# A change to a kernel

A Trainium2 kernel in raw Bass. Each change is traced through the code before it is run; then its result is given, and at the end why.

## The inputs

From the reference program:

~~~python
kernel_name = 'mk_seq_postln_d2_jaxref_r8_3bbc88'
~~~

The reference program's inputs, by name, type and shape:

~~~text
L0_attn_x: float32 [4, 1024, 256]
L0_attn_slope_rate: float32 [16, 1, 1]
L0_attn_W_qkvu: float32 [1024, 256]
L0_attn_W_out: float32 [256, 256]
L0_ffn_w_gate_up: float32 [2048, 256]
L0_ffn_w_proj: float32 [256, 1024]
L1_attn_Wq: float32 [256, 256]
L1_attn_bq: float32 [256]
L1_attn_Wk: float32 [256, 256]
L1_attn_bk: float32 [256]
L1_attn_Wv: float32 [256, 256]
L1_attn_bv: float32 [256]
L1_attn_Wo: float32 [256, 256]
L1_attn_bo: float32 [256]
L1_ffn_W_fc: float32 [1024, 256]
L1_ffn_W_proj: float32 [256, 1024]
~~~

## The kernel

This version passes the check below. Parts that the changes do not touch are left out, as marked.

~~~python
from contextlib import ExitStack
import concourse.bass as bass
from concourse import mybir
F32 = mybir.dt.float32
BF16 = mybir.dt.bfloat16
F16 = mybir.dt.float16
I32 = mybir.dt.int32
ALU = mybir.AluOpType
ACT = mybir.ActivationFunctionType
AX_X = mybir.AxisListType.X
REDUCE_MAX = bass.bass_isa.ReduceOp.max
B, S, D = 4, 1024, 256
P = 128
KB = D // P
TB = S // P
NT = B * TB
H, HD = 16, 16
HP = 32
HU = 4
NU = H // HU
HB = P // HD
PARTS = 3
PAIRS = [(0, 0), (1, 0), (0, 1), (1, 1), (2, 0), (0, 2)]
KROWS = len(PAIRS) * HD
MROWS = PARTS
N = 512
MLP = 1024
MB = MLP // P
GRP = 4
GROUP = 64
Q_EPS, LN_EPS, ATTN_EPS, RMS_EPS = 1e-8, 1e-5, 1e-6, 1.1920928955078125e-07
SCORE_SCALE = HD ** -0.5
SAFE = 40.0
NORM_LIMIT = (SAFE / SCORE_SCALE) ** 2
C_ID, C_LAG, C_CAUSAL, C_STEP, C_HEAD, C_GRP, C_ONE = (i * P for i in range(7))
C_COS = 7 * P
C_SIN = C_COS + TB * HD
C_TAIL = C_SIN + TB * HD
C_ALL = C_TAIL + 1
class Counter:
    def __init__(self, sem):
        self.sem, self.count = sem, 0
class Queue:
    def __init__(self, own):
        self.own, self.items, self.seen = own, [], {}
    def wait(self, *marks):
        for mark in marks:
            if isinstance(mark, list):
                self.wait(*mark)
            elif mark is not None:
                counter, value = mark
                if self.seen.get(id(counter), 0) < value:
                    self.seen[id(counter)] = value
                    self.items.append(lambda e, s=counter.sem, v=value: e.wait_ge(s, v))
    def run(self, build):
        self.items.append(build)
    def step(self, build, by=1, counter=None):
        counter = counter or self.own
        counter.count += by
        self.items.append(lambda e: build(e).then_inc(counter.sem, by))
        return counter, counter.count
    def dma(self, counter, out, in_):
        return self.step(lambda e: e.dma_start(out, in_), 16, counter)
    def begin_if(self, own):
        self.outer = (self.items, self.own, dict(self.seen))
        self.items, self.own = [], own or self.own
    def end_if(self, read_flag):
        inner = self.items
        self.items, self.own, self.seen = self.outer
        def branch(e):
            with e.If(read_flag(e) == 0):
                for item in inner:
                    item(e)
        self.items.append(branch)
def program(nc, x_d, xT_d, slope_rows_d, slope_heads_d, w_qkvu_d, w_out_d, w_gu_d, w_proj0_d,
            w_qkv_d, b_qkv_d, w_o_d, b_o_d, w_fc_d, w_proj1_d, const_d, out_d):
    with ExitStack() as whole:
        def sem(name):
            return Counter(whole.enter_context(nc.semaphore(name)))
        PE, AC, VE, PO, SP = (Queue(sem(n)) for n in ("pe_done", "act_done", "dve_done", "pool_done", "sp_done"))
        engines = (PE, AC, VE, PO)
        names = {}
        def sb_in(scope):
            def sb(name, shape, dt):
                names[name] = names.get(name, 0) + 1
                name = name if names[name] == 1 else f"{name}_{names[name]}"
                return scope.enter_context(nc.sbuf_tensor(name, shape, dt))
            return sb
        sb = sb_in(whole)
# ... lines 90 to 98 left out
        std = sb("std", [P, 2, TB], F32)
        rstd = sb("rstd", [P, 2, TB], F32)
        no_shift = sb("no_shift_flag", [1, 1], I32)
        pairs = [whole.enter_context(nc.psum_tensor(f"psum{i}", [P, 2 * N], F32)) for i in range(4)]
        bank = [pairs[i // 2][:, i % 2 * N:(i % 2 + 1) * N] for i in range(8)]
        read = [[] for _ in range(8)]
        part_d = [nc.dram_tensor(f"parts_dram{i}", [B, 2 * KB, PARTS, P, S], BF16, kind="Internal").ap() for i in range(2)]
        shift_d = nc.dram_tensor("shifts", [B * NU, PARTS, HU * TB, P], BF16, kind="Internal").ap()
        s_const, s_raw, s_out = sem("const_in"), sem("raw_in"), sem("out")
        s_xT = [sem(f"xT_in{i}") for i in range(2)]
        s_w = [sem(f"weights_in{i}") for i in range(4)]
        s_x = [sem(f"x_in{i}") for i in range(B)]
        s_part = [sem(f"parts_out{i}") for i in range(4)]
        s_stack = [sem(f"stack_in{i}") for i in range(2)]
        g_pe, g_ve, g_in, g_out, g_sp = (sem(f"general_{n}") for n in ("pe", "dve", "stack_in", "shift_out", "shift_in"))
        def barrier(*extra):
            for q in (*engines, SP):
                q.wait(*[(e.own, e.own.count) for e in engines], *extra)
            for r in read:
                r.clear()
        def last_of(q):
            return q.own, q.own.count
        class Ring:
            def __init__(self, *banks):
                self.banks, self.n = banks, 0
            def take(self):
                b = self.banks[self.n % len(self.banks)]
                self.n += 1
                PE.wait(read[b])
                return b
        def matmul(out, lhsT, rhs, start, stop, last=False):
            def f(e):
                return e.matmul(out, lhsT, rhs, start=start, stop=stop, skip_group_check=True)
            return PE.step(f) if last else PE.run(f)
        def transpose(out, in_, last=False):
            n = in_.shape[0]
            def f(e):
                return e.transpose(out, in_, ident[0:n, 0:n])
            return PE.step(f) if last else PE.run(f)
        def act(out, in_, func, **k):
            return AC.step(lambda e: e.activation(out, in_, func, **k))
        def copy(q, out, in_):
            return act(out, in_, ACT.Copy) if q is AC else q.step(lambda e: e.tensor_copy(out, in_))
        def tt(q, out, a, b, op):
            return q.step(lambda e: e.tensor_tensor(out, a, b, op))
        def ts(q, out, a, s1, s2, op0, op1=None):
            if op1 is None:
                return q.step(lambda e: e.tensor_scalar(out, a, s1, s2, op0))
            return q.step(lambda e: e.tensor_scalar(out, a, s1, s2, op0, op1))
        def stt(out, a, s, b, op0, op1):
            return VE.step(lambda e: e.scalar_tensor_tensor(out=out, in0=a, scalar=s, in1=b, op0=op0, op1=op1))
        def fill(q, out, value):
            return q.step(lambda e: e.memset(out, value))
        def reciprocal(out, in_):
            return VE.step(lambda e: e.reciprocal(out, in_))
        ln_used = [None, None]
        def ln_stats(slot, i, t, summed):
            VE.wait(summed, ln_used[slot])
            m = VE.step(lambda e: e.bn_stats(stats[:, slot, i, :], x[:, t, :]))
            VE.wait(m)
            return VE.step(lambda e: e.bn_aggr(mv[:, slot, i, :], stats[:, slot, i, :]))
        def ln_finish(slot, t0, n):
            AC.wait(last_of(VE))
            m = act(std[:, slot, 0:n], mv[:, slot, 0:n, 1], ACT.Sqrt, bias=ln_eps[:, :], scale=1.0)
            VE.wait(m)
            m = reciprocal(rstd[:, slot, 0:n], std[:, slot, 0:n])
            VE.wait(m)
            done = [ts(VE, x[:, t0 + i, :], x[:, t0 + i, :], mv[:, slot, i, 0:1], rstd[:, slot, i:i + 1],
                       ALU.subtract, ALU.mult) for i in range(n)]
            ln_used[slot] = done[-1]
            return done
        m_const = SP.dma(s_const, const[:, :], const_d)
        for tile, value in ((ln_eps, LN_EPS), (attn_eps, ATTN_EPS), (rms_eps, RMS_EPS)):
            m_eps = fill(PO, tile[:, :], value)
        for q in engines:
            q.wait(m_const)
        AC.wait(m_eps)
        m_group_ones = copy(AC, group_ones[:, :], const[:, C_GRP:C_GRP + P])
        PE.wait(m_group_ones)
        def ternary(sb, jobs, ring, peak, measured):
            raw = sb("tq_raw", [P, N], F32)
            wb, mag, sign, scale, gate, hat = (sb(f"tq_{n}", [P, N], BF16) for n in ("wb", "mag", "sign", "scale", "gate", "hat"))
# ... lines 181 to 184 left out
            for src, dst, in_bf16 in jobs:
                for c in range(0, src.shape[1], N):
# ... lines 187 to 195 left out
                    m_sum = matmul(bank[p], group_ones[:, :], mag[:, :], True, True, last=True)
                    VE.wait(m_sum)
                    m_scale = ts(VE, scale[:, :], bank[p], 1.0 / GROUP, Q_EPS, ALU.mult, ALU.max)
                    read[p] = [m_scale]
# ... lines 200 to 208 left out
                    m_hat = tt(VE, hat[:, :], gate[:, :], scale[:, :], ALU.mult)
                    PO.wait(m_hat)
                    w, d = (wb, gate) if in_bf16 else (raw, diff)
                    m_diff = tt(PO, d[:, :], hat[:, :], w[:, :], ALU.subtract)
                    PO.wait(m_diff)
                    used = tt(PO, dst[:, c:c + N], w[:, :], d[:, :], ALU.add)
                    yield
        def split(out, src, rest, ready):
            AC.wait(ready)
            m_hi = copy(AC, out(0), src)
            VE.wait(m_hi)
            m_rest = tt(VE, rest, src, out(0), ALU.subtract)
            AC.wait(m_rest)
            m_mid = copy(AC, out(1), rest)
            PO.wait(m_mid)
            return m_rest, tt(PO, out(2), rest, out(1), ALU.subtract)
        def load_stacks(layer, u, slot, q_stack, k_stack, counter):
            b, unit = divmod(u, NU)
            half, row = unit // 2, (unit % 2) * HU * HD
            for r, (kp, qp) in enumerate(PAIRS):
                for stack, blk, part in ((q_stack, half, qp), (k_stack, KB + half, kp)):
                    src = part_d[layer][b, blk, part, row:row + HU * HD, :].rearrange("(h d) t -> d h t", d=HD)
                    mark = SP.dma(counter, stack[r * HD:(r + 1) * HD, slot], src)
            return mark
        def heads(ap):
            return ap.rearrange("p (h d) -> p h d", d=HD)
        def across(ap, n):
            return ap.unsqueeze(2).to_broadcast([P, ap.shape[1], n])
        def linear_attention(outer):
            C = GRP
            T = C * P
            SEGS = NT // C
# ... lines 241 to 244 left out
            with ExitStack() as scope:
                sb = sb_in(scope)
                xT = sb("xT", [P, 2, KB, T], F32)
# ... lines 248 to 256 left out
                qkT = sb("qkT", [P, 2, 2 * KB, T], F32)
                rest = sb("rest", [P, 2, T], F32)
                parts = sb("parts", [P, 2, PARTS, T], BF16)
                q_stack = sb("q_stack", [KROWS, KB, HB, T], BF16)
                k_stack = sb("k_stack", [KROWS, KB, HB, T], BF16)
                v_pad = sb("v_pad", [P, 2, C, H, HP], F32)
                u = sb("u", [P, 2, C, D], F32)
                k_dec = sb("k_dec", [P, 2, C, D], F32)
# ... lines 265 to 269 left out
                square = sb("square", [P, 2, C, HU * HD], F32)
# ... lines 271 to 273 left out
                def kv_at(s, c, half):
                    return kv_first[:, s % 3, half] if c == 0 else kv_next[:, s % 2, half, c - 1]
                def load_xT(s, freed):
                    SP.wait(freed)
                    return SP.dma(s_xT[s % 2], xT[:, s % 2], xT_d[:, s * T:(s + 1) * T].rearrange("(k p) t -> p k t", p=P))
# ... lines 279 to 288 left out
                m_zero = fill(PO, kv_first[:, :, :, :, :], 0.0)
                PE.wait(m_w, m_zero)
                AC.wait(m_zero)
                def decay_tables():
# ... lines 293 to 314 left out
                def turns(what):
                    count[what] += 1
                    return (count[what] - 1) % 2
# ... lines 318 to 335 left out
                def decay_queries(s, m_taken):
                    VE.wait(m_taken)
                    for half in range(KB):
                        q = qkT[:, s % 2, half, :].rearrange("p (c t) -> p c t", c=C)
                        m_qd[s] = tt(VE, q, q, q_decay[:, half, :].unsqueeze(1).to_broadcast([P, C, P]), ALU.mult)
# ... lines 341 to 385 left out
                def fetch(s, half):
                    b, t = divmod(s * T, S)
                    SP.wait(sent[s, half], sent[s, KB + half], stack_used[half])
                    for r, (kp, qp) in enumerate(PAIRS):
                        for stack, blk, part in ((q_stack, half, qp), (k_stack, KB + half, kp)):
                            src = part_d[0][b, blk, part, :, t:t + T].rearrange("(h d) t -> d h t", d=HD)
                            stack_in[s, half] = SP.dma(s_stack[half], stack[r * HD:(r + 1) * HD, half], src)
                def scores(s, unit, c):
                    half, i = unit // 2, turns("scored")
                    p = score_ring.take()
                    PE.wait(stack_in[s, half])
                    for j in range(HU):
                        h = unit % 2 * HU + j
                        m = matmul(bank[p][:, j * P:(j + 1) * P], k_stack[:, half, h, c * P:(c + 1) * P],
                                   q_stack[:, half, h, c * P:(c + 1) * P], True, True, last=j == HU - 1)
                    stack_used[half] = m
                    VE.wait(m, scored_used[i])
                    m = tt(VE, scored[:, i, :].rearrange("p (h t) -> p h t", h=HU), bank[p].rearrange("p (h t) -> p h t", h=HU),
                           decay[:, unit * HU:(unit + 1) * HU, :], ALU.mult)
                    read[p] = [m]
                    return i, m
# ... lines 407 to 442 left out
                def root(s):
                    z = s % 2
                    for unit in range(1, NU):
                        VE.wait(last_of(VE))
                        m = tt(VE, msq[:, z, 0, :], msq[:, z, 0, :], msq[:, z, unit, :], ALU.add)
                    AC.wait(m, inv_used[z])
                    msq_used[z] = m = act(inv[:, z, :], msq[:, z, 0, :], ACT.Sqrt, bias=attn_eps[:, :], scale=1.0 / D)
                    VE.wait(m)
                    m = reciprocal(inv[:, z, :], inv[:, z, :])
                    VE.wait(m, x_in[s * C // TB])
                gT_in = {}
                def turn_gated(s, i):
                    z, j = s % 2, turns("gT")
                    p = token_ring.take()
                    PE.wait(gated[s])
                    for k in range(KB):
                        m = transpose(bank[p][:, k * P:(k + 1) * P], u[:, z, i, k * P:(k + 1) * P], last=k == KB - 1)
                    u_used[z] = m
                    AC.wait(m, gT_used[j])
                    m = act(gT[:, j], bank[p][:, 0:D].rearrange("p (k t) -> p k t", k=KB), ACT.Copy)
                    read[p] = [m]
                    gT_in[s, i] = j, m
# ... lines 465 to 477 left out
                def projections(s):
                    taken = []
                    for blk in (0, KB, 1, KB + 1):
                        yield lambda blk=blk: taken.append(query_key(s, blk))
                    yield lambda: (value_gate(s, 0), decay_queries(s, taken))
                    for i in range(1, C):
                        yield lambda i=i: value_gate(s, i)
                    for c in range(0, C, 2):
                        yield lambda c=c: (states(s, c), states(s, c + 1))
                def outputs(s):
                    yield lambda: (root(s), turn_gated(s, 0))
                    for i in range(C):
                        yield lambda i=i: (i + 1 < C and turn_gated(s, i + 1), output(s, i))
                    yield lambda: ln_finish(s % 2, s * C, C)
# ... lines 492 to 536 left out
        def mlp(layer, w_in, w_proj16, gated, store):
            with ExitStack() as scope:
                sb = sb_in(scope)
                T = GRP * P
                w_proj = sb("w_proj", [P, MB, D], F32)
# ... lines 542 to 557 left out
                def turn(g):
                    s = g % 2
                    for i in range(0, GRP, 2):
                        p = turn_ring.take()
                        for n in range(2):
                            for k in range(KB):
                                m = transpose(bank[p][:, (k * 2 + n) * P:(k * 2 + n + 1) * P],
                                              x[:, g * GRP + i + n, k * P:(k + 1) * P], last=n == 1 and k == KB - 1)
                        hi, lo = (xT[:, s, part, :, i * P:(i + 2) * P] for part in range(2))
                        src = bank[p].rearrange("p (k t) -> p k t", k=KB)
                        AC.wait(m, xT_used[s])
                        m_hi = copy(AC, hi, src)
                        VE.wait(m_hi)
                        m_lo = tt(VE, lo, src, hi, ALU.subtract)
                        read[p] = [m_lo]
                    return m_lo
                def expand(g, m_x):
# ... lines 575 to 577 left out
                    for hb in range(MB):
# ... lines 579 to 609 left out
                        else:
                            AC.wait(square_used[c])
                            m = act(square[:, c, :], h, ACT.Square)
                            PO.wait(m, m_total)
                            square_used[c] = m_total = tt(PO, total[:, s, :], total[:, s, :], square[:, c, :], ALU.add)
                    xT_used[s] = last_of(PE)
                    hidden_in[s], total_in[s] = m_h, m_total
                def project(g):
                    s = g % 2
                    PE.wait(hidden_in[s], total_in[s])
                    p = sum_ring.take()
                    for n in range(GRP):
                        m = matmul(bank[p][:, n:n + 1], total[:, s, n * P:(n + 1) * P], const[:, C_ONE:C_ONE + 1],
                                   True, True, last=n == GRP - 1)
                    total_used[s] = m
                    AC.wait(m, root_used[s])
                    m = act(root[:, s, :], bank[p][:, 0:GRP], ACT.Sqrt, bias=rms_eps[:, :], scale=1.0 / MLP)
                    read[p] = [m]
                    VE.wait(m)
                    root_used[s] = m_inv = reciprocal(inv[:, s, :], root[:, s, :])
                    VE.wait(m_inv)
                    for n in range(GRP):
                        p = proj_ring.take()
                        for hb in range(MB):
                            m = matmul(bank[p][:, 0:D], hidden[:, s, hb, n * P:(n + 1) * P], w_proj[:, hb, :],
                                       hb == 0, hb == MB - 1, last=hb == MB - 1)
                        VE.wait(m)
                        xt = x[:, g * GRP + n, :]
                        m = stt(xt, bank[p][:, 0:D], inv[:, s, n:n + 1], xt, ALU.mult, ALU.add)
                        read[p] = [m]
                        ln_stats(s, n, g * GRP + n, m)
                    hidden_used[s] = last_of(PE)
                    done = ln_finish(s, g * GRP, GRP)
                    if store:
                        SP.wait(done[-1])
                        SP.dma(s_out, out_d[g * T:(g + 1) * T, :].rearrange("(n p) d -> p n d", p=P),
                               x[:, g * GRP:(g + 1) * GRP, :])
# ... lines 647 to 656 left out
        def softmax_attention(outer):
# ... lines 658 to 661 left out
            with ExitStack() as scope:
                sb = sb_in(scope)
                v_all = sb("v_all", [P, NT, H, HP], F32)
                w_o = sb("w_o", [P, KB, D], F32)
                SP.dma(s_w[3], w_o[:, :, :], w_o_d.rearrange("(k p) n -> p k n", p=P))
                m_ones = fill(PO, v_all[:, :, :, :], 1.0)
                with ExitStack() as inner:
                    m_w_o, m_norms, sent = rotary_projection(sb_in(inner), v_all, m_ones)
                    barrier(*sent)
                attend(sb, v_all, w_o, m_w_o, w_fc, w_proj, peak)
            return w_fc, w_proj, peak
        def rotary_projection(sb, v_all, m_ones):
            QK = 2 * D
            w_qkv = sb("w_qkv", [P, KB, 3 * D], F32)
            b_qkv = sb("b_qkv", [P, 3 * D], F32)
            b_o = sb("b_o", [P, D], F32)
            xT = sb("xT1", [P, 2, KB, P], F32)
            qk = sb("qk", [P, 2, QK], F32)
            by_cos = sb("by_cos", [P, 2, QK], F32)
            by_sin = sb("by_sin", [P, 2, QK], F32)
            rotated = sb("rotated", [P, 2, QK], F32)
            square = sb("square_qk", [P, 2, QK], F32)
            norm = sb("norm", [P, 2, 2 * H], F32)
            top = sb("top", [P, 2 * H], F32)
            top2 = sb("top2", [P, 2], F32)
            top_all = sb("top_all", [P, 2], F32)
            rest = sb("rest1", [P, 2, QK], F32)
            parts = sb("parts1", [P, 2, 2 * KB, PARTS, S], BF16)
            m_w = None
            SP.dma(s_w[3], b_qkv[:, :], b_qkv_d)
            SP.dma(s_w[3], b_o[:, :], b_o_d)
            m_w = SP.dma(s_w[3], w_qkv[:, :, :], w_qkv_d.rearrange("(k p) n -> p k n", p=P))
            for q in (PE, VE, PO):
                q.wait(m_w)
            m_top = fill(VE, top[:, :], 0.0)
            VE.wait(m_ones)
            x_ring, qk_ring, v_ring, turn_ring = Ring(0, 1), Ring(2, 3), Ring(4, 5), Ring(6, 7)
            xT_used, cos_used, rot_used, sq_used, rest_used = ([None] * 2 for _ in range(5))
            parts_sent = [None, None]
            sent = []
            def turn(t, m_rot):
                s, ps, i = t % 2, t // TB % 2, t % TB
                p = turn_ring.take()
                PE.wait(m_rot)
                for blk in range(2 * KB):
                    m = transpose(bank[p][:, blk * P:(blk + 1) * P], rotated[:, s, blk * P:(blk + 1) * P], last=blk == 2 * KB - 1)
                rot_used[s] = m
                if i == 0:
                    AC.wait(parts_sent[ps])
                    PO.wait(parts_sent[ps])
                VE.wait(rest_used[s])
                m_free, m_parts = split(lambda k: parts[:, ps, :, k, i * P:(i + 1) * P],
                                        bank[p].rearrange("p (b t) -> p b t", b=2 * KB),
                                        rest[:, s, :].rearrange("p (b t) -> p b t", b=2 * KB), m)
                read[p] = [m_free]
                rest_used[s] = m_parts
                if i == TB - 1:
                    SP.wait(m_parts)
                    for blk in range(2 * KB):
                        parts_sent[ps] = SP.dma(s_part[2 + ps], part_d[1][t // TB, blk].rearrange("c p t -> p c t"), parts[:, ps, blk])
                    sent.append(parts_sent[ps])
            m_rot = None
            for t in range(NT):
                s, i = t % 2, t % TB
                p = x_ring.take()
                for k in range(KB):
                    m = transpose(bank[p][:, k * P:(k + 1) * P], x[:, t, k * P:(k + 1) * P], last=k == KB - 1)
                PO.wait(m)
                m_bo = tt(PO, x[:, t, :], x[:, t, :], b_o[:, :], ALU.add)
                AC.wait(m, xT_used[s])
                m = act(xT[:, s], bank[p][:, 0:D].rearrange("p (k t) -> p k t", k=KB), ACT.Copy)
                read[p] = [m]
                PE.wait(m)
                p, pv = qk_ring.take(), v_ring.take()
                for k in range(KB):
                    m_qk = matmul(bank[p], xT[:, s, k, :], w_qkv[:, k, 0:QK], k == 0, k == KB - 1, last=k == KB - 1)
                for k in range(KB):
                    m_v = matmul(bank[pv][:, 0:D], xT[:, s, k, :], w_qkv[:, k, QK:3 * D], k == 0, k == KB - 1, last=k == KB - 1)
                xT_used[s] = m_v
                VE.wait(m_qk, cos_used[s])
                m = tt(VE, qk[:, s, :], bank[p], b_qkv[:, 0:QK], ALU.add)
                read[p] = [m]
                VE.wait(m_v)
                read[pv] = [tt(VE, v_all[:, t, :, 0:HD], heads(bank[pv][:, 0:D]), heads(b_qkv[:, QK:3 * D]), ALU.add)]
                PO.wait(m)
                VE.wait(m)
                def table(col, a, n):
                    return const[:, col + i * HD + a:col + i * HD + a + n].unsqueeze(1).to_broadcast([P, 2 * H, n])
                m_cos = tt(PO, heads(by_cos[:, s, :]), heads(qk[:, s, :]), table(C_COS, 0, HD), ALU.mult)
                half = HD // 2
                for a, c in ((0, half), (half, 0)):
                    m = tt(VE, heads(by_sin[:, s, :])[:, :, a:a + half], heads(qk[:, s, :])[:, :, c:c + half],
                           table(C_SIN, a, half), ALU.mult)
                VE.wait(m, m_cos, rot_used[s], sq_used[s])
                new_rot = cos_used[s] = tt(VE, rotated[:, s, :], by_cos[:, s, :], by_sin[:, s, :], ALU.add)
                PO.wait(new_rot)
                AC.wait(new_rot, last_of(VE))
                sq_used[s] = m = act(square[:, s, :], rotated[:, s, :], ACT.Square)
                if t:
                    turn(t - 1, m_rot)
                m_rot = new_rot
                VE.wait(m)
                m = VE.step(lambda e, s=s: e.tensor_reduce(norm[:, s, :], heads(square[:, s, :]), AX_X, ALU.add))
                VE.wait(m, m_top)
                m_top = tt(VE, top[:, :], top[:, :], norm[:, s, :], ALU.max)
                AC.wait(m)
            turn(NT - 1, m_rot)
            VE.wait(m_top)
            m = VE.step(lambda e: e.tensor_reduce(top2[:, :], top[:, :].rearrange("p (a h) -> p a h", a=2), AX_X, ALU.max))
            PO.wait(m)
            m = PO.step(lambda e: e.partition_all_reduce(top_all[:, :], top2[:, :], P, REDUCE_MAX))
            VE.wait(m)
            m = tt(VE, top2[0:1, 0:1], top_all[0:1, 0:1], top_all[0:1, 1:2], ALU.mult)
            VE.wait(m)
            m = ts(VE, no_shift[:, :], top2[0:1, 0:1], NORM_LIMIT, None, ALU.is_le)
            return m_w, m, sent
        def attend(sb, v_all, w_o, m_w_o, w_fc, w_proj, peak):
            ROWS = KROWS + MROWS
            q_stack = sb("q_stack1", [ROWS, 2, HU, S], BF16)
            k_stack = sb("k_stack1", [ROWS, 2, HU, S], BF16)
            prob = sb("prob", [P, 4, 2 * N], F32)
            oT = sb("oT1", [P, 2, S], F32)
            attended = sb("attended", [P, 2, TB, D], F32)
            recip = sb("recip", [P, 2, 4 * HU], F32)
            aT = sb("aT", [P, 2, KB, P], F32)
            row_max = sb("row_max", [P, HU * TB], F32)
            shift = sb("shift", [HU * TB, PARTS, P], BF16)
            shift_rest = sb("shift_rest", [HU * TB, P], F32)
            m = fill(VE, q_stack[KROWS:ROWS, :, :, :], 0.0)
            m_rows = fill(VE, k_stack[KROWS:ROWS, :, :, :], 1.0)
            flags = {}
            def flag_of(e):
                if id(e) not in flags:
                    flags[id(e)] = e.value_load(no_shift[0:1, 0:1], min_val=0, max_val=1)
                return flags[id(e)]
            PE.wait(m_rows)
            SP.wait(m_rows)
            PE.begin_if(g_pe)
            VE.begin_if(g_ve)
            SP.begin_if(None)
            slot_free = {}
            for u in range(B * NU):
                SP.wait(slot_free.get("pe"))
                m_in = load_stacks(1, u, 0, q_stack, k_stack, g_in)
                PE.wait(m_in)
                for n in range(HU * TB):
                    j, i = divmod(n, TB)
                    r = n % 3
                    PE.wait(slot_free.get(r))
                    for a in range(2):
                        m = matmul(pairs[r][:, a * N:(a + 1) * N], q_stack[0:KROWS, 0, j, i * P:(i + 1) * P],
                                   k_stack[0:KROWS, 0, j, a * N:(a + 1) * N], True, True, last=a == 1)
                    VE.wait(m, slot_free.get("turned"))
                    slot_free[r] = VE.step(lambda e, n=n, r=r: e.reduce_max(row_max[:, n:n + 1], pairs[r][:, :], AX_X))
                slot_free["pe"] = m
                VE.wait(slot_free[r])
                m = ts(VE, row_max[:, :], row_max[:, :], -1.0, None, ALU.mult)
                PE.wait(m)
                turned = bank[6][0:HU * TB, 0:P]
                slot_free["turned"] = m = transpose(turned, row_max[:, :], last=True)
                VE.wait(m, slot_free.get("out"))
                m = VE.step(lambda e: e.tensor_copy(shift[:, 0, :], turned))
                VE.wait(m)
# ... lines 825 to 829 left out
                PE.wait(m)
                SP.wait(m)
                slot_free["out"] = SP.dma(g_out, shift_d[u].rearrange("c r p -> r c p"), shift[:, :, :])
            SP.wait(slot_free["out"])
            for q in (PE, VE, SP):
                q.end_if(flag_of)
            turn_ring = Ring(6, 7)
            quantize = ternary(sb, [(w_fc_d, w_fc, False), (w_proj1_d, w_proj, False)], Ring(6, 7), peak, w_fc)
            steps = [(u, th, kb) for u in range(B * NU) for th in range(2) for kb in range(TB)]
            slot_used, prob_used, exp_done = [None] * 2, [None] * 4, {}
            score_read = [None, None]
            oT_used, att_used, aT_used = [None] * 2, [None] * 2, [None] * 2
            stack_in, evacuated = {}, {}
            later = []
            def fetch(u):
                s = u % 2
                SP.wait(slot_used[s])
                SP.begin_if(None)
                SP.wait(SP.dma(g_sp, q_stack[KROWS:ROWS, s].rearrange("c h t -> c (h t)"), shift_d[u].rearrange("c r p -> c (r p)")))
                SP.end_if(flag_of)
                stack_in[u] = load_stacks(1, u, s, q_stack, k_stack, s_stack[s])
            def scores(n):
                u, th, kb = steps[n]
                s = u % 2
                PE.wait(stack_in[u])
                for pair in range(2):
                    buf = n % 2 * 2 + pair
                    PE.wait(score_read[pair])
                    for a in range(2):
                        j = pair * 2 + a
                        m = matmul(pairs[pair][:, a * N:(a + 1) * N], k_stack[:, s, j, kb * P:(kb + 1) * P],
                                   q_stack[:, s, j, th * N:(th + 1) * N], True, True, last=a == 1)
                    AC.wait(m, prob_used[buf])
                    score_read[pair] = exp_done[buf] = act(prob[:, buf, :], pairs[pair][:, :], ACT.Exp, scale=SCORE_SCALE)
                slot_used[s] = m
            def weigh(n):
# ... lines 866 to 868 left out
                if kb == 0:
                    PE.wait(read[p])
                for j in range(HU):
                    buf = n % 2 * 2 + j // 2
# ... lines 873 to 904 left out
            def turn_out(b, i, m_att):
                p = turn_ring.take()
                PE.wait(m_att)
                for k in range(KB):
                    m = transpose(bank[p][:, k * P:(k + 1) * P], attended[:, b % 2, i, k * P:(k + 1) * P], last=k == KB - 1)
                att_used[b % 2] = m
                VE.wait(m, aT_used[i % 2])
                m = copy(VE, aT[:, i % 2], bank[p][:, 0:D].rearrange("p (k t) -> p k t", k=KB))
                read[p] = [m]
                turned_out[i] = m
            def project(b, i):
                p = turn_ring.take()
                PE.wait(turned_out[i])
                for k in range(KB):
                    m = matmul(bank[p][:, 0:D], aT[:, i % 2, k, :], w_o[:, k, :], k == 0, k == KB - 1, last=k == KB - 1)
                aT_used[i % 2] = m
                VE.wait(m)
                xt = x[:, b * TB + i, :]
                m = tt(VE, xt, bank[p][:, 0:D], xt, ALU.add)
                read[p] = [m]
                ln_stats(b % 2, i, b * TB + i, m)
            PE.wait(m_w_o)
            fetch(0)
            fetch(1)
            scores(0)
            for n, (u, th, kb) in enumerate(steps):
                if n + 1 < len(steps):
# ... lines 932 to 954 left out
            def _(e, queue=queue):
                for item in queue.items:
                    item(e)
# ... lines 958 to 977 left out
def kernel(**inputs):
# ... lines 979 to 982 left out
    def rows(w):
        return w.reshape(-1, P, w.shape[1]).transpose(1, 0, 2).reshape(P, -1)
    x = a["L0_attn_x"].reshape(NT * P, D)
    slope = a["L0_attn_slope_rate"].reshape(H)
    arrays = {
        "x": x,
        "xT": x.T,
        "slope_rows": np.tile(slope, (P, 1)),
# ... lines 991 to 993 left out
        "w_gu": rows(a["L0_ffn_w_gate_up"].T),
        "w_proj0": rows(a["L0_ffn_w_proj"].T),
        "w_qkv": np.concatenate([a["L1_attn_Wq"].T, a["L1_attn_Wk"].T, a["L1_attn_Wv"].T], 1),
        "b_qkv": np.tile(np.concatenate([a["L1_attn_bq"], a["L1_attn_bk"], a["L1_attn_bv"]]), (P, 1)),
        "w_o": a["L1_attn_Wo"].T,
        "b_o": np.tile(a["L1_attn_bo"], (P, 1)),
        "w_fc": rows(a["L1_ffn_W_fc"].T),
# ... lines 1001 to 1005 left out
    args = [nc.dram_tensor(k, v.shape, mybir.dt.from_np(v.dtype), kind="ExternalInput").ap() for k, v in arrays.items()]
    out = nc.dram_tensor("out", (NT * P, D), F32, kind="ExternalOutput").ap()
# ... lines 1008 to 1011 left out
~~~

## The check

Each version is built for the chip and then run in the instruction-level simulator with its race detector on. The run must end, and the outputs must be finite and agree with the reference within bounds. A version can fail by a data race, a semaphore race, a deadlock, NaN or inf, wrong values, a read of memory that it has not written, or a refusal by the build. The simulator fills memory that was never written with NaN and refuses most reads of bytes that still belong to an earlier tile.

## Change 1, to the kernel above

~~~diff
--- before.py
+++ after.py
@@ -73,7 +73,7 @@
                     item(e)
         self.items.append(branch)
 def program(nc, x_d, xT_d, slope_rows_d, slope_heads_d, w_qkvu_d, w_out_d, w_gu_d, w_proj0_d,
-            w_qkv_d, b_qkv_d, w_o_d, b_o_d, w_fc_d, w_proj1_d, const_d, out_d):
+            w_qkv_d, b_qk_d, b_v_d, w_o_d, b_o_d, w_fc_d, w_proj1_d, const_d, out_d):
     with ExitStack() as whole:
         def sem(name):
             return Counter(whole.enter_context(nc.semaphore(name)))
@@ -99,6 +99,8 @@
         std = sb("std", [P, 2, TB], F32)
         rstd = sb("rstd", [P, 2, TB], F32)
         no_shift = sb("no_shift_flag", [1, 1], I32)
+        q_stacks = sb("q_stacks", [KROWS + MROWS, 2 * HU * S], BF16)
+        k_stacks = sb("k_stacks", [KROWS + MROWS, 2 * HU * S], BF16)
         pairs = [whole.enter_context(nc.psum_tensor(f"psum{i}", [P, 2 * N], F32)) for i in range(4)]
         bank = [pairs[i // 2][:, i % 2 * N:(i % 2 + 1) * N] for i in range(8)]
         read = [[] for _ in range(8)]
@@ -170,6 +172,10 @@
         m_const = SP.dma(s_const, const[:, :], const_d)
         for tile, value in ((ln_eps, LN_EPS), (attn_eps, ATTN_EPS), (rms_eps, RMS_EPS)):
             m_eps = fill(PO, tile[:, :], value)
+        for stacks, value in ((q_stacks, 0.0), (k_stacks, 1.0)):
+            PO.wait(last_of(PO))
+            fill(PO, stacks[KROWS:, :], value)
+        PO.wait(last_of(PO))
         for q in engines:
             q.wait(m_const)
         AC.wait(m_eps)
@@ -257,8 +263,7 @@
                 qkT = sb("qkT", [P, 2, 2 * KB, T], F32)
                 rest = sb("rest", [P, 2, T], F32)
                 parts = sb("parts", [P, 2, PARTS, T], BF16)
-                q_stack = sb("q_stack", [KROWS, KB, HB, T], BF16)
-                k_stack = sb("k_stack", [KROWS, KB, HB, T], BF16)
+                q_stack, k_stack = (a[0:KROWS, :].rearrange("p (k h t) -> p k h t", k=KB, h=HB) for a in (q_stacks, k_stacks))
                 v_pad = sb("v_pad", [P, 2, C, H, HP], F32)
                 u = sb("u", [P, 2, C, D], F32)
                 k_dec = sb("k_dec", [P, 2, C, D], F32)
@@ -663,17 +668,23 @@
                 sb = sb_in(scope)
                 v_all = sb("v_all", [P, NT, H, HP], F32)
                 w_o = sb("w_o", [P, KB, D], F32)
+                b_v = sb("b_v", [P, KB], F32)
                 SP.dma(s_w[3], w_o[:, :, :], w_o_d.rearrange("(k p) n -> p k n", p=P))
+                SP.dma(s_w[3], b_v[:, :], b_v_d)
                 m_ones = fill(PO, v_all[:, :, :, :], 1.0)
+                q_stack, k_stack = (a[:, :].rearrange("p (s h t) -> p s h t", s=2, h=HU) for a in (q_stacks, k_stacks))
                 with ExitStack() as inner:
-                    m_w_o, m_norms, sent = rotary_projection(sb_in(inner), v_all, m_ones)
-                    barrier(*sent)
-                attend(sb, v_all, w_o, m_w_o, w_fc, w_proj, peak)
+                    m_w, stack_in, parts_sent = rotary_projection(sb_in(inner), v_all, m_ones, q_stack, k_stack)
+                    barrier(*parts_sent)
+                PE.wait(m_w)
+                VE.wait(m_w)
+                attend(sb, v_all, w_o, b_v, w_fc, w_proj, peak, q_stack, k_stack, stack_in)
             return w_fc, w_proj, peak
-        def rotary_projection(sb, v_all, m_ones):
+        def rotary_projection(sb, v_all, m_ones, q_stack, k_stack):
             QK = 2 * D
+            T = GRP * P
             w_qkv = sb("w_qkv", [P, KB, 3 * D], F32)
-            b_qkv = sb("b_qkv", [P, 3 * D], F32)
+            b_qk = sb("b_qk", [P, QK], F32)
             b_o = sb("b_o", [P, D], F32)
             xT = sb("xT1", [P, 2, KB, P], F32)
             qk = sb("qk", [P, 2, QK], F32)
@@ -686,64 +697,41 @@
             top2 = sb("top2", [P, 2], F32)
             top_all = sb("top_all", [P, 2], F32)
             rest = sb("rest1", [P, 2, QK], F32)
-            parts = sb("parts1", [P, 2, 2 * KB, PARTS, S], BF16)
-            m_w = None
-            SP.dma(s_w[3], b_qkv[:, :], b_qkv_d)
+            parts = sb("parts1", [P, 2, 2 * KB, PARTS, T], BF16)
+            SP.dma(s_w[3], b_qk[:, :], b_qk_d)
             SP.dma(s_w[3], b_o[:, :], b_o_d)
             m_w = SP.dma(s_w[3], w_qkv[:, :, :], w_qkv_d.rearrange("(k p) n -> p k n", p=P))
+            m_top = fill(VE, top[:, :], 0.0)
             for q in (PE, VE, PO):
                 q.wait(m_w)
-            m_top = fill(VE, top[:, :], 0.0)
-            VE.wait(m_ones)
+            AC.wait(m_ones)
             x_ring, qk_ring, v_ring, turn_ring = Ring(0, 1), Ring(2, 3), Ring(4, 5), Ring(6, 7)
-            xT_used, cos_used, rot_used, sq_used, rest_used = ([None] * 2 for _ in range(5))
-            parts_sent = [None, None]
-            sent = []
-            def turn(t, m_rot):
-                s, ps, i = t % 2, t // TB % 2, t % TB
-                p = turn_ring.take()
-                PE.wait(m_rot)
-                for blk in range(2 * KB):
-                    m = transpose(bank[p][:, blk * P:(blk + 1) * P], rotated[:, s, blk * P:(blk + 1) * P], last=blk == 2 * KB - 1)
-                rot_used[s] = m
-                if i == 0:
-                    AC.wait(parts_sent[ps])
-                    PO.wait(parts_sent[ps])
-                VE.wait(rest_used[s])
-                m_free, m_parts = split(lambda k: parts[:, ps, :, k, i * P:(i + 1) * P],
-                                        bank[p].rearrange("p (b t) -> p b t", b=2 * KB),
-                                        rest[:, s, :].rearrange("p (b t) -> p b t", b=2 * KB), m)
-                read[p] = [m_free]
-                rest_used[s] = m_parts
-                if i == TB - 1:
-                    SP.wait(m_parts)
-                    for blk in range(2 * KB):
-                        parts_sent[ps] = SP.dma(s_part[2 + ps], part_d[1][t // TB, blk].rearrange("c p t -> p c t"), parts[:, ps, blk])
-                    sent.append(parts_sent[ps])
-            m_rot = None
-            for t in range(NT):
-                s, i = t % 2, t % TB
+            xT_used, qk_used, rot_used, sq_used, norm_used, rest_used, parts_sent = ([None] * 2 for _ in range(7))
+            xT_in, m_sum, m_rot, m_sq, stack_in = {}, {}, {}, {}, {}
+            def turn_x(t):
                 p = x_ring.take()
                 for k in range(KB):
                     m = transpose(bank[p][:, k * P:(k + 1) * P], x[:, t, k * P:(k + 1) * P], last=k == KB - 1)
+                AC.wait(m, xT_used[t % 2])
+                xT_in[t] = act(xT[:, t % 2], bank[p][:, 0:D].rearrange("p (k t) -> p k t", k=KB), ACT.Copy)
+                read[p] = [xT_in[t]]
                 PO.wait(m)
-                m_bo = tt(PO, x[:, t, :], x[:, t, :], b_o[:, :], ALU.add)
-                AC.wait(m, xT_used[s])
-                m = act(xT[:, s], bank[p][:, 0:D].rearrange("p (k t) -> p k t", k=KB), ACT.Copy)
-                read[p] = [m]
-                PE.wait(m)
+                tt(PO, x[:, t, :], x[:, t, :], b_o[:, :], ALU.add)
+            def project(t):
+                s, i = t % 2, t % TB
+                PE.wait(xT_in[t])
                 p, pv = qk_ring.take(), v_ring.take()
                 for k in range(KB):
                     m_qk = matmul(bank[p], xT[:, s, k, :], w_qkv[:, k, 0:QK], k == 0, k == KB - 1, last=k == KB - 1)
                 for k in range(KB):
                     m_v = matmul(bank[pv][:, 0:D], xT[:, s, k, :], w_qkv[:, k, QK:3 * D], k == 0, k == KB - 1, last=k == KB - 1)
                 xT_used[s] = m_v
-                VE.wait(m_qk, cos_used[s])
-                m = tt(VE, qk[:, s, :], bank[p], b_qkv[:, 0:QK], ALU.add)
+                VE.wait(m_qk, qk_used[s])
+                m = tt(VE, qk[:, s, :], bank[p], b_qk[:, :], ALU.add)
                 read[p] = [m]
-                VE.wait(m_v)
-                read[pv] = [tt(VE, v_all[:, t, :, 0:HD], heads(bank[pv][:, 0:D]), heads(b_qkv[:, QK:3 * D]), ALU.add)]
-                PO.wait(m)
+                AC.wait(m_v)
+                read[pv] = [act(v_all[:, t, :, 0:HD], heads(bank[pv][:, 0:D]), ACT.Copy)]
+                PO.wait(m, m_rot.get(t - 2))
                 VE.wait(m)
                 def table(col, a, n):
                     return const[:, col + i * HD + a:col + i * HD + a + n].unsqueeze(1).to_broadcast([P, 2 * H, n])
@@ -752,20 +740,68 @@
                 for a, c in ((0, half), (half, 0)):
                     m = tt(VE, heads(by_sin[:, s, :])[:, :, a:a + half], heads(qk[:, s, :])[:, :, c:c + half],
                            table(C_SIN, a, half), ALU.mult)
-                VE.wait(m, m_cos, rot_used[s], sq_used[s])
-                new_rot = cos_used[s] = tt(VE, rotated[:, s, :], by_cos[:, s, :], by_sin[:, s, :], ALU.add)
-                PO.wait(new_rot)
-                AC.wait(new_rot, last_of(VE))
-                sq_used[s] = m = act(square[:, s, :], rotated[:, s, :], ACT.Square)
-                if t:
-                    turn(t - 1, m_rot)
-                m_rot = new_rot
-                VE.wait(m)
-                m = VE.step(lambda e, s=s: e.tensor_reduce(norm[:, s, :], heads(square[:, s, :]), AX_X, ALU.add))
+                qk_used[s] = m_cos
+                m_sum[t] = [m, m_cos]
+            def rotate(t):
+                s = t % 2
+                VE.wait(m_sum[t], rot_used[s])
+                m_rot[t] = tt(VE, rotated[:, s, :], by_cos[:, s, :], by_sin[:, s, :], ALU.add)
+            def square_norms(t):
+                s = t % 2
+                AC.wait(m_rot[t], sq_used[s])
+                m_sq[t] = act(square[:, s, :], rotated[:, s, :], ACT.Square)
+            def measure(t):
+                nonlocal m_top
+                s = t % 2
+                VE.wait(m_sq[t], norm_used[s])
+                sq_used[s] = m = VE.step(lambda e: e.tensor_reduce(norm[:, s, :], heads(square[:, s, :]), AX_X, ALU.add))
                 VE.wait(m, m_top)
-                m_top = tt(VE, top[:, :], top[:, :], norm[:, s, :], ALU.max)
-                AC.wait(m)
-            turn(NT - 1, m_rot)
+                norm_used[s] = m_top = tt(VE, top[:, :], top[:, :], norm[:, s, :], ALU.max)
+            def turn_qk(t):
+                s, ps, i = t % 2, t // GRP % 2, t % GRP
+                p = turn_ring.take()
+                PE.wait(m_rot[t])
+                for blk in range(2 * KB):
+                    m = transpose(bank[p][:, blk * P:(blk + 1) * P], rotated[:, s, blk * P:(blk + 1) * P], last=blk == 2 * KB - 1)
+                rot_used[s] = [m, m_sq.get(t)]
+                hi, mid, lo = (parts[:, ps, :, k, i * P:(i + 1) * P] for k in range(PARTS))
+                src = bank[p].rearrange("p (b t) -> p b t", b=2 * KB)
+                r = rest[:, s, :].rearrange("p (b t) -> p b t", b=2 * KB)
+                AC.wait(m, parts_sent[ps])
+                m = copy(AC, hi, src)
+                VE.wait(m, rest_used[s])
+                m = tt(VE, r, src, hi, ALU.subtract)
+                read[p] = [m]
+                def finish():
+                    AC.wait(m)
+                    m_mid = copy(AC, mid, r)
+                    PO.wait(m_mid, parts_sent[ps])
+                    rest_used[s] = m_lo = tt(PO, lo, r, mid, ALU.subtract)
+                    if i == GRP - 1:
+                        b, t0 = divmod((t - i) * P, S)
+                        SP.wait(m_lo)
+                        for blk in range(2 * KB):
+                            parts_sent[ps] = SP.dma(s_part[2 + ps], part_d[1][b, blk, :, :, t0:t0 + T].rearrange("c p t -> p c t"), parts[:, ps, blk])
+                        if t == TB - 1:
+                            SP.wait(*parts_sent)
+                            for u in range(2):
+                                stack_in[u] = load_stacks(1, u, u, q_stack, k_stack, s_stack[u])
+                return finish
+            turn_x(0)
+            for t in range(NT + 2):
+                finish = turn_qk(t - 2) if t >= 2 else None
+                if t + 1 < NT:
+                    turn_x(t + 1)
+                if t < NT:
+                    project(t)
+                if 0 <= t - 1 < NT:
+                    rotate(t - 1)
+                if finish:
+                    finish()
+                if 0 <= t - 1 < NT:
+                    square_norms(t - 1)
+                if t >= 2:
+                    measure(t - 2)
             VE.wait(m_top)
             m = VE.step(lambda e: e.tensor_reduce(top2[:, :], top[:, :].rearrange("p (a h) -> p a h", a=2), AX_X, ALU.max))
             PO.wait(m)
@@ -773,12 +809,10 @@
             VE.wait(m)
             m = tt(VE, top2[0:1, 0:1], top_all[0:1, 0:1], top_all[0:1, 1:2], ALU.mult)
             VE.wait(m)
-            m = ts(VE, no_shift[:, :], top2[0:1, 0:1], NORM_LIMIT, None, ALU.is_le)
-            return m_w, m, sent
-        def attend(sb, v_all, w_o, m_w_o, w_fc, w_proj, peak):
+            ts(VE, no_shift[:, :], top2[0:1, 0:1], NORM_LIMIT, None, ALU.is_le)
+            return m_w, stack_in, parts_sent
+        def attend(sb, v_all, w_o, b_v, w_fc, w_proj, peak, q_stack, k_stack, stack_in):
             ROWS = KROWS + MROWS
-            q_stack = sb("q_stack1", [ROWS, 2, HU, S], BF16)
-            k_stack = sb("k_stack1", [ROWS, 2, HU, S], BF16)
             prob = sb("prob", [P, 4, 2 * N], F32)
             oT = sb("oT1", [P, 2, S], F32)
             attended = sb("attended", [P, 2, TB, D], F32)
@@ -787,15 +821,14 @@
             row_max = sb("row_max", [P, HU * TB], F32)
             shift = sb("shift", [HU * TB, PARTS, P], BF16)
             shift_rest = sb("shift_rest", [HU * TB, P], F32)
-            m = fill(VE, q_stack[KROWS:ROWS, :, :, :], 0.0)
-            m_rows = fill(VE, k_stack[KROWS:ROWS, :, :, :], 1.0)
             flags = {}
             def flag_of(e):
                 if id(e) not in flags:
                     flags[id(e)] = e.value_load(no_shift[0:1, 0:1], min_val=0, max_val=1)
                 return flags[id(e)]
-            PE.wait(m_rows)
-            SP.wait(m_rows)
+            def load_shifts(u, counter):
+                return SP.dma(counter, q_stack[KROWS:ROWS, u % 2].rearrange("c h t -> c (h t)"), shift_d[u].rearrange("c r p -> c (r p)"))
+            SP.wait(*stack_in.values())
             PE.begin_if(g_pe)
             VE.begin_if(g_ve)
             SP.begin_if(None)
@@ -830,7 +863,11 @@
                 PE.wait(m)
                 SP.wait(m)
                 slot_free["out"] = SP.dma(g_out, shift_d[u].rearrange("c r p -> r c p"), shift[:, :, :])
-            SP.wait(slot_free["out"])
+            SP.wait(slot_free["out"], slot_free["pe"])
+            m_in = load_stacks(1, 0, 0, q_stack, k_stack, g_in)
+            for u in range(2):
+                m_shift = load_shifts(u, g_sp)
+            PE.wait(m_in, m_shift)
             for q in (PE, VE, SP):
                 q.end_if(flag_of)
             turn_ring = Ring(6, 7)
@@ -839,13 +876,12 @@
             slot_used, prob_used, exp_done = [None] * 2, [None] * 4, {}
             score_read = [None, None]
             oT_used, att_used, aT_used = [None] * 2, [None] * 2, [None] * 2
-            stack_in, evacuated = {}, {}
             later = []
             def fetch(u):
                 s = u % 2
                 SP.wait(slot_used[s])
                 SP.begin_if(None)
-                SP.wait(SP.dma(g_sp, q_stack[KROWS:ROWS, s].rearrange("c h t -> c (h t)"), shift_d[u].rearrange("c r p -> c (r p)")))
+                SP.wait(load_shifts(u, g_sp))
                 SP.end_if(flag_of)
                 stack_in[u] = load_stacks(1, u, s, q_stack, k_stack, s_stack[s])
             def scores(n):
@@ -909,7 +945,7 @@
                     m = transpose(bank[p][:, k * P:(k + 1) * P], attended[:, b % 2, i, k * P:(k + 1) * P], last=k == KB - 1)
                 att_used[b % 2] = m
                 VE.wait(m, aT_used[i % 2])
-                m = copy(VE, aT[:, i % 2], bank[p][:, 0:D].rearrange("p (k t) -> p k t", k=KB))
+                m = tt(VE, aT[:, i % 2], bank[p][:, 0:D].rearrange("p (k t) -> p k t", k=KB), across(b_v[:, :], P), ALU.add)
                 read[p] = [m]
                 turned_out[i] = m
             def project(b, i):
@@ -923,9 +959,6 @@
                 m = tt(VE, xt, bank[p][:, 0:D], xt, ALU.add)
                 read[p] = [m]
                 ln_stats(b % 2, i, b * TB + i, m)
-            PE.wait(m_w_o)
-            fetch(0)
-            fetch(1)
             scores(0)
             for n, (u, th, kb) in enumerate(steps):
                 if n + 1 < len(steps):
@@ -994,7 +1027,8 @@
         "w_gu": rows(a["L0_ffn_w_gate_up"].T),
         "w_proj0": rows(a["L0_ffn_w_proj"].T),
         "w_qkv": np.concatenate([a["L1_attn_Wq"].T, a["L1_attn_Wk"].T, a["L1_attn_Wv"].T], 1),
-        "b_qkv": np.tile(np.concatenate([a["L1_attn_bq"], a["L1_attn_bk"], a["L1_attn_bv"]]), (P, 1)),
+        "b_qk": np.tile(np.concatenate([a["L1_attn_bq"], a["L1_attn_bk"]]), (P, 1)),
+        "b_v": a["L1_attn_bv"].reshape(KB, P).T,
         "w_o": a["L1_attn_Wo"].T,
         "b_o": np.tile(a["L1_attn_bo"], (P, 1)),
         "w_fc": rows(a["L1_ffn_W_fc"].T),
~~~

### Trace

1. Hunks in order.
 - `program` takes `b_qk_d, b_v_d` in place of `b_qkv_d`.
 - `q_stacks`, `k_stacks` [99, 8192] BF16 become whole-program buffers; Pool fills rows 96 to 98 with 0 and 1.
 - Layer 0's `q_stack`/`k_stack` become views of rows 0 to 95.
 - `softmax_attention`: new `b_v` [P, 2] on `s_w[3]`, stack views, barrier on `parts_sent`.
 - `rotary_projection`: `parts1` holds 512 tokens; the loop is split into `turn_x`, `project`, `rotate`, `square_norms`, `measure`, `turn_qk`/`finish`; the V copy moves to ACT without bias; units 0 and 1 load at t = 7.
 - `attend`: own stacks, fills and first fetches go; the If branch reloads unit 0 and loads two shifts on `g_sp`.
 - `turn_out` adds `b_v`; the host arrays follow.

2. Arguments and bias. The arrays run `w_qkv, b_qk, b_v, w_o`, as do the parameters. `b_v` is `reshape(KB, P).T`, so b_v[p, k] = bv[128k + p]. `aT` holds column 128k + p of `attended` on partition p. `across(b_v[:, :], P)` gives [128, 2, 128], the shape of both `aT[:, i % 2]` and the bank view. Is the move valid? Softmax weights sum to one, so a bias on V passes through normalization unchanged, provided `attended` is the normalized result; `weigh` is partly left out, but `recip` and the ones in `v_all` fit that. The VectorE operation has one PSUM and one SBUF input, within the PSUM rule of the Trainium skill. `VE.wait(m_w)` covers the load: `m_w` is the last cumulative value of `s_w[3]`, after w_o, b_v, b_qk, b_o and w_qkv. This closes.

3. Stack rows 96 to 98. `fill(PO, stacks[KROWS:, :], value)` starts at partition 96 and spans three, in SBUF, on an engine that can reach it. Readers are the 99-row score matmuls, and later writers are `load_shifts`. Do they follow the fill? `barrier` makes PE and SP wait for `PO`'s whole count. Layer 0 and `load_stacks` touch rows 0 to 95 only. `m_eps` is still the eps mark. Ordered.

4. Layer 0 views. k=2, h=8, t=512 gives 8192 elements, the tensor's row. Could the layer-1 load overwrite layer-0 operands in use? The load at t = 7 follows `SP.wait(m_lo)`, which follows `AC`'s mid copy, the VE subtract and a PE transpose queued after every layer-0 matmul. The Trainium skill's TensorE page says matmuls complete in program order. No overlap remains.

5. const 4612, x 32768, stacks 32768, `w_fc` and `w_proj` 8192 if 16-bit (their allocation is left out; the split of `xT` into hi and lo and the name `w_proj16` fit), v_all 65536, w_o 2048, b_v 8, w_qkv 6144, b_qk 2048, b_o 1024, xT1 2048, six 4096-byte buffers 24576, norm/top/top2/top_all 400, parts1 24576. The sum is 206748, plus about 1 to 2 KB of small tiles. Usable space is about 212992 by the Trainium skill's SBUF page. It fits, with roughly 4 to 5 KiB spare. `attend` grows by 8 bytes.

6. First trips. Before the loop, `turn_x(0)` uses bank 0 and xT slot 0. t=0: `turn_x(1)` uses bank 1, then `project(0)` uses banks 2 and 4. t=1: `turn_x(2)` waits `xT_used[0]`, the m_v of tile 0; `project(1)` uses banks 3 and 5; `rotate(0)`; `square_norms(0)`. t=2: `turn_qk(0)` on bank 6, `turn_x(3)`, `project(2)`, `rotate(1)`, `finish`, `square_norms(1)`, `measure(0)`. All marks looked up exist: `m_rot.get(0)` in `project(2)` was set at t=1, and `m_sq.get(0)` in `turn_qk(0)` also at t=1.

7. Slot reuse at a middle trip, tile 10 over tile 8.
 - `qk`: the VE add waits `qk_used` (Pool's m_cos of 8); VE's own reads of 8 were completed by the wait on `m_sum[8]` in `rotate(8)`.
 - `by_cos`: Pool waits `m_rot[8]`.
 - `by_sin`: VE waits its later qk add, whose cumulative count includes `rotate(8)`.
 - `rotated`: `rotate(10)` runs at t=11 and waits `rot_used[0]` = [transpose of 8, square of 8], set at t=10.
 - `square`: waits the reduce of 8, issued at t=10. `norm`: `norm_used` is the max of 8.
 - `rest`: `rest_used` is Pool's m_lo, which itself waited for ACT's mid read.
Each is closed by its wait.

8. PSUM. Bank 6/7 is read by ACT (hi), then by VE after `VE.wait(m, ...)`; `read[p]` is the VE mark. Banks 4/5 are released by ACT's V copy, 2/3 by VE, 0/1 by ACT. Two engines never meet in one bank. The V copy writes `v_all` after `AC.wait(m_ones)`, so the ones fill does not land late.

9. Parts and loads. Tiles 0 to 3 fill ps 0, tiles 4 to 7 ps 1. At t=3, `finish` sends four DMAs of [128, 3, 512], s_part[2] to +64. Tile 8 waits that mark on AC before writing hi. Does the DMA wait for hi and mid also? `SP.wait(m_lo)`: Pool waited on ACT's mid, and cumulative counts cover the four tiles. At tile 7, `SP.wait(*parts_sent)` covers both halves of batch 0, so `load_stacks` for units 0 and 1 reads finished DRAM. The last tile, 31, is turned at t=33 (range 34). `barrier(*parts_sent)` holds the last cumulative values, so the shorter list loses nothing, and later `fetch` calls on SP follow it.

10. Deadlock question. Every wait names a mark already produced in the order the queues are built, DMA marks included. That order is a valid schedule, so no cycle exists.

11. `attend`. `SP.wait(*stack_in.values())` precedes the If, so the general branch's overwrite of slot 0 follows the early load. The branch loads units only into slot 0; slot 1 keeps unit 1. At its end `SP.wait(slot_free["out"], slot_free["pe"])`, unit 0 is reloaded, shifts 0 and 1 go to rows 96 to 98, and `PE.wait(m_in, m_shift)` covers both. Could a later `g_sp` increment satisfy that wait? The next comes in `fetch(2)`, after `slot_used`, hence after PE passed. Without the branch, scores wait `stack_in[u]` and the rows hold 0 and 1. `slot_used` starts as None, but for the later fetches it is set by `scores`; the loop's calls are left out.

12. Removed names. `evacuated` goes; no printed line reads it, and parts of `weigh` and the main loop are left out, so the question stays open there. `m_norms` was not read; `no_shift` is covered by the barrier's VE count. The removed `PE.wait(m_w_o)` is replaced by `PE.wait(m_w)`, a later value of the same counter.

13. Weighing. No fault follows from the printed lines. The riskiest new access is the load of units 0 and 1 into shared stacks during the projection, closed by `SP.wait(*parts_sent)`, `SP.wait(*stack_in.values())` and `PE.wait(m_in, m_shift)`. The residual risk is space and an unseen use of `evacuated`. The forecast is that the version passes.

Verdict before the run: it passes the check (chance of passing: 84 in 100).

### Result

The version passed the check.

## Why change 1 passed

A near version failed with a data race:

~~~text
RaceCondition: Serialization hazard (Pool instruction with Q7 core 6 writing SBUF partitions 96-111 then Pool instruction with Q7 core 0 writing SBUF partitions 96-111): the earlier instruction is Pool instruction #7 and engine Pool is only synchronized with Pool instructions through #4 when the current instruction issues; two Q7 cores both reading, or both writing, the same 16 SBUF partitions at the same time can corrupt data and hang the Pool engine (seen on trn2 hardware). Make the Pool engine wait for the earlier instruction's completion before it issues the current one.
Earlier instruction:
[cut]
~~~

From that version to this one:

~~~diff
--- before.py
+++ after.py
@@ -173,6 +173,8 @@
         for tile, value in ((ln_eps, LN_EPS), (attn_eps, ATTN_EPS), (rms_eps, RMS_EPS)):
             m_eps = fill(PO, tile[:, :], value)
-        fill(PO, q_stacks[KROWS:, :], 0.0)
-        fill(PO, k_stacks[KROWS:, :], 1.0)
+        for stacks, value in ((q_stacks, 0.0), (k_stacks, 1.0)):
+            PO.wait(last_of(PO))
+            fill(PO, stacks[KROWS:, :], value)
+        PO.wait(last_of(PO))
         for q in engines:
             q.wait(m_const)
@@ -673,6 +675,6 @@
                 q_stack, k_stack = (a[:, :].rearrange("p (s h t) -> p s h t", s=2, h=HU) for a in (q_stacks, k_stacks))
                 with ExitStack() as inner:
-                    m_w, stack_in = rotary_projection(sb_in(inner), v_all, m_ones, q_stack, k_stack)
-                    barrier()
+                    m_w, stack_in, parts_sent = rotary_projection(sb_in(inner), v_all, m_ones, q_stack, k_stack)
+                    barrier(*parts_sent)
                 PE.wait(m_w)
                 VE.wait(m_w)
@@ -809,6 +811,5 @@
             VE.wait(m)
             ts(VE, no_shift[:, :], top2[0:1, 0:1], NORM_LIMIT, None, ALU.is_le)
-            SP.wait(*parts_sent)
-            return m_w, stack_in
+            return m_w, stack_in, parts_sent
         def attend(sb, v_all, w_o, b_v, w_fc, w_proj, peak, q_stack, k_stack, stack_in):
             ROWS = KROWS + MROWS
~~~

The easiest place to break was Pool's own queue. The eps fills `fill(PO, tile[:, :], value)` start at partition 0, so their Q7 core 6 writes partitions 96-111. `fill(PO, stacks[KROWS:, :], value)` starts at partition 96, so its core 0 writes 96 to 98, within that same group of 16.

The near version issued `fill(PO, q_stacks[KROWS:, :], 0.0)` straight after the eps fills. Its message reports exactly this: core 6, then core 0, on partitions 96-111, with Pool synchronized only through #4 while the earlier instruction is #7. The pair is likely the last eps fill and the `q_stacks` fill; the listing of the earlier instruction is cut.

The deciding rule, that two cores must not both write the same 16 partitions at once, comes from the message. The Trainium skill's GPSIMD page supplies the cause: consecutive Pool instructions are not a barrier between Q7 cores. The buffers differ, so the hazard lies in the partition group, not in shared bytes.

In the passing version `PO.wait(last_of(PO))` before each fill makes Pool wait for completion. The same line after the loop protects the opposite order, core 0 and then core 6 of the next fill that starts at partition 0. That opposite order alone is not run.

On a chip. No chip run of this version is shown, and a pass in the simulator leaves that open.

The trace in hindsight. The forecast was right, but its reasons missed the real risk. Step 3 decided the fills: it checked legality, readers and later writers, yet never weighed the Pool neighbours or the three added waits.

Step 13 is false in "The riskiest new access is the load of units 0 and 1 into shared stacks": the near version's run failed at the Pool fills, which `PO.wait(last_of(PO))` protects.

The byte sum of step 5 recounts to 206748, but it rested on a guess about `w_fc` and `w_proj`; the pass settles that the buffers fit. Step 12 left `evacuated` open, resting on left-out lines; the pass shows no unseen use broke the build or the run. Step 11 rested on left-out loop calls.

To carry over. When a change adds a Pool instruction whose operand starts at a partition other than 0, map its Q7 cores from that start and check for a completion wait against the Pool instructions before and after it, not only its direct neighbours, even where the buffers differ.
